# A change to a kernel

A Trainium2 kernel in Tile for eight cores. Each change is traced through the code before it is run; then its result is given, and at the end why.

## The inputs

From the reference program:

~~~python
kernel_name = 'mk_flamingo_gated_d1_seqx_r2_026acd'
~~~

The reference program's inputs, by name, type and shape, before any split over the cores:

~~~text
x: bfloat16 [2, 1024, 2048]
ctx_4096: bfloat16 [2, 2048, 2048]
g_xattn: bfloat16 [1]
g_ffn: bfloat16 [1]
L0_xattn_x1_scale: bfloat16 [1]
L0_xattn_x1_zp: bfloat16 [1]
L0_xattn_x2_scale: bfloat16 [1]
L0_xattn_x2_zp: bfloat16 [1]
L0_ffn_U: bfloat16 [2048, 512]
L0_ffn_S: bfloat16 [512]
L0_ffn_V: bfloat16 [2048, 512]
~~~

## The kernel

This version passes the check below.

~~~python
import concourse.bass as bass
import concourse.tile as tile
from concourse import mybir
from concourse.libnrt import get_dma_mask_from_physical, logical_to_physical_core_id
from concourse.masks import make_identity
F32 = mybir.dt.float32
BF16 = mybir.dt.bfloat16
F16 = mybir.dt.float16
ALU = mybir.AluOpType
ACT = mybir.ActivationFunctionType
ENG = mybir.EngineType
POOL = ENG.Pool
P = 128
D = 2048
TOK = 512
NT = TOK // P
KT = D // P
KH = KT // 2
C = 1024
NB = C // 512
CK = C // P
R = 512
RK = R // P
OFF = 1024.0
EPS = 1e-5
GROUPS = [list(range(8))]
def input_shard_spec():
    return {
        "x": ("core_a", "core_b", None),
        "ctx_4096": ("core_a", "core_b", "hbm"),
        "L0_ffn_U": ("hbm", ("core_a", "core_b")),
        "L0_ffn_V": (None, ("core_a", "core_b")),
        "L0_ffn_S": (("core_a", "core_b"),),
    }
def kernel(tc, ins, outs):
    nc = tc.nc
    x, ctx = ins["x"], ins["ctx_4096"]
    U, S, V = ins["L0_ffn_U"], ins["L0_ffn_S"], ins["L0_ffn_V"]
    out = outs[0]
    pid_sp = nc.sync.partition_id()
    pid_act = nc.scalar.partition_id()
    pid_dve = nc.vector.partition_id()
    is0 = nc.sync.snap(pid_sp == 0)
    row_sp = nc.sync.snap((pid_sp % 2) * P)
    hcol_sp = nc.sync.snap((pid_sp % 2) * C)
    kcol_sp = nc.sync.snap(((pid_sp // 2) % 2) * C)
    ocol_sp = nc.sync.snap(C - ((pid_sp // 2) % 2) * C)
    slot_act = nc.scalar.snap((pid_act % 2) * C)
    blk_act = nc.scalar.snap((pid_act // 2) * C)
    blk_dve = nc.vector.snap((pid_dve // 2) * C)
    vh_dve = nc.vector.snap((pid_dve % 2) * C)
    with (
        tc.tile_pool(name="const", bufs=1) as cp,
        tc.tile_pool(name="big", bufs=1) as bp,
        tc.tile_pool(name="stage", bufs=4) as sp,
        tc.tile_pool(name="work", bufs=2) as wp,
        tc.tile_pool(name="small", bufs=2) as mp,
        tc.tile_pool(name="pmm", bufs=4, space=bass.MemoryType.PSUM) as pmm,
        tc.tile_pool(name="ptr", bufs=2, space=bass.MemoryType.PSUM) as ptr,
        tc.tile_pool(name="ph", bufs=1, space=bass.MemoryType.PSUM) as ph,
    ):
        xo = [bp.tile([P, D], BF16, name=f"xo{j}") for j in range(2)]
        xr = [bp.tile([P, C], BF16, name=f"xr{t}") for t in range(NT)]
        q1T = [[bp.tile([P, 2 * KH * P], F16, name=f"q1T{j}_{f}") for f in range(2)] for j in range(2)]
        q2 = [bp.tile([P, C], F16, name=f"q2_{k}") for k in range(KT)]
        vf = bp.tile([P, KT * P], BF16, name="vf")
        vt = bp.tile([P, RK * CK * P], BF16, name="vt")
        ut = bp.tile([P, CK, P], BF16, name="ut")
        uT = bp.tile([P, RK * C], BF16, name="uT")
        recv = [bp.tile([P, 8, C], BF16, name=f"recv{t}") for t in range(NT)]
        peer = [bp.tile([P, R // 2 + 2], F32, name=f"peer{t}") for t in range(NT)]
        sc1 = cp.tile([P, 2], BF16, name="sc1")
        sc2 = cp.tile([P, 2], BF16, name="sc2")
        sc3 = cp.tile([P, 2], BF16, name="sc3")
        f1 = cp.tile([P, 4], F32, name="f1")
        f2 = cp.tile([P, 4], F32, name="f2")
        nz1 = cp.tile([P, 1], F32, name="nz1")
        th = cp.tile([P, 2], F32, name="th")
        coef = cp.tile([P, 2], F32, name="coef")
        sv = cp.tile([P, 1], BF16, name="sv")
        sg = cp.tile([P, 1], F32, name="sg")
        epst = cp.tile([P, 1], F32, name="epst")
        warm = cp.tile([P, 1], F32, name="warm")
        ident = cp.tile([P, P], F16, name="ident")
        identb = cp.tile([P, P], BF16, name="identb")
        ones = cp.tile([P, 1], F16, name="ones")
        onesb = cp.tile([P, 1], BF16, name="onesb")
        dummy = cp.tile([P, 512], F16, name="dummy")
        c_in = [None] * KH
        ps, xbs, x1s, sums_, x1Ts, pays, hss = {}, {}, {}, {}, {}, {}, {}
        def stats(j):
            st = mp.tile([P, 4, 6], F32, name="st")
            for i in range(4):
                nc.vector.bn_stats(st[:, i, :], xo[j][:, i * 512:(i + 1) * 512])
            mv = mp.tile([P, 2], F32, name="mv")
            nc.vector.bn_aggr(mv[:], st[:])
            rs = mp.tile([P, 3], F32, name="rs")
            nc.scalar.activation(rs[:, 0:1], mv[:, 1:2], ACT.Sqrt, bias=epst[:])
            return mv, rs
        def chain(mv, rs):
            nc.vector.reciprocal(rs[:, 0:1], rs[:, 0:1])
            nc.vector.tensor_tensor(rs[:, 1:2], rs[:, 0:1], f1[:, 2:3], op=ALU.mult)
            nc.vector.scalar_tensor_tensor(rs[:, 2:3], in0=mv[:, 0:1], scalar=rs[:, 1:2], in1=f1[:, 3:4], op0=ALU.mult, op1=ALU.subtract)
        def affine(k, act):
            if act:
                nc.scalar.activation(q2[k][:], c_in[k][:], ACT.Identity, scale=f2[:, 2:3], bias=f2[:, 3:4])
            else:
                nc.vector.tensor_scalar(q2[k][:], c_in[k][:], f2[:, 2:3], f2[:, 3:4], op0=ALU.mult, op1=ALU.add)
        def clip(dst):
            nc.vector.tensor_scalar(dst, dst, OFF, OFF + 255.0, op0=ALU.max, op1=ALU.min)
        def mm(t, k):
            if k == 0:
                ps[t] = [pmm.tile([P, 512], F32, name="mm") for _ in range(NB)]
            w = q1T[t // 2][k // KH][:, (t % 2) * C + (k % KH) * P:(t % 2) * C + (k % KH + 1) * P]
            for n in range(NB):
                nc.tensor.matmul(ps[t][n][:], lhsT=w, rhs=q2[k][:, n * 512:(n + 1) * 512], start=(k == 0), stop=(k == KT - 1))
        def rowsum(t):
            pr = ph.tile([P, 1], F32, name="pr")
            for k in range(KT):
                w = q1T[t // 2][k // KH][:, (t % 2) * C + (k % KH) * P:(t % 2) * C + (k % KH + 1) * P]
                nc.tensor.matmul(pr[:], lhsT=w, rhs=ones[:], start=(k == 0), stop=(k == KT - 1))
            bias = mp.tile([P, 1], F32, name="bias")
            nc.vector.tensor_tensor(bias[:], pr[:], coef[:, 1:2], op=ALU.mult)
            xbs[t] = wp.tile([P, C], F32, name="xb")
            nc.scalar.activation(xbs[t][:], xr[t][:], ACT.Identity, bias=bias[:])
        def evac1(t, n):
            if n == 0:
                x1s[t] = wp.tile([P, C], BF16, name="x1", bufs=3)
                sums_[t] = mp.tile([P, 2], F32, name="sums", bufs=3)
            sl = slice(n * 512, (n + 1) * 512)
            nc.vector.scalar_tensor_tensor(x1s[t][:, sl], in0=ps[t][n][:], scalar=coef[:, 0:1], in1=xbs[t][:, sl], op0=ALU.mult, op1=ALU.add, accum_out=sums_[t][:, n:n + 1])
        def tx1(t, n):
            if n == 0:
                x1Ts[t] = wp.tile([P, CK, P], BF16, name="x1T")
            pt = ptr.tile([P, 4, P], BF16, name="pt")
            for j in range(4):
                nc.tensor.transpose(pt[:, j, :], x1s[t][:, (n * 4 + j) * P:(n * 4 + j + 1) * P], identb[:])
            nc.scalar.copy(x1Ts[t][:, n * 4:(n + 1) * 4, :], pt[:])
        def ffn1(t):
            pay = wp.tile([P, R // 2 + 2], F32, name="pay")
            stat = pay[:, R // 2:]
            junk = wp.tile([P, C], BF16, name="junk", bufs=1)
            nc.scalar.activation(junk[:], x1s[t][:], ACT.Square, accum_out=stat[:, 1:2])
            nc.vector.tensor_tensor(stat[:, 0:1], sums_[t][:, 0:1], sums_[t][:, 1:2], op=ALU.add)
            hp = ph.tile([P, RK, P], F32, name="hp")
            for r in range(RK):
                for k in range(CK):
                    nc.tensor.matmul(hp[:, r, :], lhsT=vt[:, (r * CK + k) * P:(r * CK + k + 1) * P], rhs=x1Ts[t][:, k, :], start=(k == 0), stop=(k == CK - 1))
            nc.scalar.copy(pay[:, 0:R // 2].bitcast(BF16), hp[:].rearrange("p a b -> p (a b)"))
            pays[t] = pay
        with (
            tc.manual_schedule(engines={ENG.PE, ENG.DVE, ENG.Activation, ENG.SP, ENG.Pool}),
            tc.collective(
                replica_groups=GROUPS,
                shared_outs=[a[:] for a in recv + peer + q1T[0] + q1T[1] + q2[KH:] + [vt, uT]],
                sems=4 + KH + 2 + NT + 2 * NT,
            ) as cc,
        ):
            free_sems = list(cc.sems)
            def places(arm):
                chip = arm.logical - arm.logical % 8
                return arm.logical % 8, [logical_to_physical_core_id(chip + i, arm.node_id_4) for i in range(8)]
            def send(xors, fn, acquire):
                sem = free_sems.pop()
                total = None
                for arm in tc.SwitchCoreId([POOL], n=256):
                    r, phys = places(arm)
                    dst, src = fn(r)
                    for xo_ in xors:
                        mask = get_dma_mask_from_physical(phys[r], phys[r ^ xo_])
                        cc.remote_dma(dst, src, remote_sem=sem, pid=phys[r ^ xo_] % 8, routing_id=arm.pa.rid, dma_engine_mask=mask)
                    got = sum(get_dma_mask_from_physical(phys[r ^ xo_], phys[r]).bit_count() for xo_ in xors)
                    assert total in (None, got)
                    total = got
                cc.wait_inc(sem, total, acquire=acquire)
            def gather(t, sl):
                sem = free_sems.pop()
                for arm in tc.SwitchCoreId([POOL], n=256):
                    r, phys = places(arm)
                    masks = [get_dma_mask_from_physical(phys[i], phys[0]) for i in range(8)]
                    if r == 0:
                        cc.wait_inc(sem, sum(m.bit_count() for m in masks[1:]), acquire=[recv[t][:, 1:, sl]])
                    else:
                        cc.remote_dma(recv[t][:, r, sl], recv[t][:, 0, sl], remote_sem=sem, pid=phys[0] % 8, routing_id=arm.pa.rid, dma_engine_mask=masks[r])
            def qpiece(j, f, rs):
                q = wp.tile([P, C], F16, name="q")
                nc.vector.tensor_scalar(q[:], xo[j][:, f * C:(f + 1) * C], rs[:, 1:2], rs[:, 2:3], op0=ALU.mult, op1=ALU.subtract)
                clip(q[:])
                return q
            def tpiece(j, f, q):
                pt = ptr.tile([P, KH * P], F16, name="pt")
                for i in range(KH):
                    nc.tensor.transpose(pt[:, i * P:(i + 1) * P], q[:, i * P:(i + 1) * P], ident[:])
                nc.scalar.activation(q1T[j][f][:, bass.ds(slot_act, C)], pt[:], ACT.Identity, bias=nz1[:])
            def spiece(j, f):
                def fn(r):
                    s = (r % 2) * C
                    return (q1T[j][f][:, s:s + C],) * 2
                send([1], fn, [q1T[j][f][:]])
            def squant(k):
                send([2], lambda r: (q2[KH + k][:], q2[k][:]), [q2[KH + k][:]])
            def exch(t):
                send([1], lambda r: (peer[t][:], pays[t][:]), [peer[t][:]])
                hs = wp.tile([P, R], BF16, name="hs")
                nc.vector.tensor_tensor(hs[:], pays[t][:, 0:R // 2].bitcast(BF16), peer[t][:, 0:R // 2].bitcast(BF16), op=ALU.add)
                tot = mp.tile([P, 4], F32, name="tot")
                nc.vector.tensor_tensor(tot[:, 0:2], pays[t][:, R // 2:], peer[t][:, R // 2:], op=ALU.add)
                nc.vector.tensor_scalar(tot[:, 0:2], tot[:, 0:2], 1.0 / D, None, op0=ALU.mult)
                nc.vector.tensor_tensor(tot[:, 2:3], tot[:, 0:1], tot[:, 0:1], op=ALU.mult)
                nc.vector.tensor_tensor(tot[:, 2:3], tot[:, 1:2], tot[:, 2:3], op=ALU.subtract)
                nc.scalar.activation(tot[:, 2:3], tot[:, 2:3], ACT.Sqrt, bias=epst[:])
                nc.vector.reciprocal(tot[:, 3:4], tot[:, 2:3])
                hss[t] = (hs, tot[:, 3:4])
            o = out.rearrange("a (b t p) (h n c) -> t n p (a b) h c", b=2, p=P, h=2, n=NB)
            def ffn2(t, n):
                hs, rstd = hss[t]
                po = pmm.tile([P, 512], F32, name="mm")
                sl = slice(n * 512, (n + 1) * 512)
                for r in range(RK):
                    nc.tensor.matmul(po[:], lhsT=hs[:, r * P:(r + 1) * P], rhs=uT[:, r * C + n * 512:r * C + (n + 1) * 512], start=(r == 0), stop=(r == RK - 1))
                nc.vector.scalar_tensor_tensor(recv[t][:, 0, sl], in0=po[:], scalar=rstd, in1=x1s[t][:, sl], op0=ALU.mult, op1=ALU.add)
                gather(t, sl)
                for h in range(2):
                    nc.sync.dma_start(out=o[t, n, :, :, h], in_=recv[t][:, h::2, sl], cond=is0)
            nc.scalar.dma_start(out=sc1[:, 0:1], in_=ins["L0_xattn_x1_scale"][:].partition_broadcast(P))
            nc.scalar.dma_start(out=sc1[:, 1:2], in_=ins["L0_xattn_x1_zp"][:].partition_broadcast(P))
            nc.scalar.dma_start(out=sc2[:, 0:1], in_=ins["L0_xattn_x2_scale"][:].partition_broadcast(P))
            nc.scalar.dma_start(out=sc2[:, 1:2], in_=ins["L0_xattn_x2_zp"][:].partition_broadcast(P))
            nc.scalar.dma_start(out=sc3[:, 0:1], in_=ins["g_xattn"][:].partition_broadcast(P))
            nc.scalar.dma_start(out=sc3[:, 1:2], in_=ins["g_ffn"][:].partition_broadcast(P))
            def load_xo(j):
                for f, col in enumerate((kcol_sp, ocol_sp)):
                    nc.sync.dma_start(out=xo[j][:, f * C:(f + 1) * C], in_=x[0, bass.ds(row_sp + 2 * P * j, P), bass.ds(col, C)])
            def load_c(k):
                c_in[k] = sp.tile([P, C], BF16, name="c_in")
                nc.sync.dma_start(out=c_in[k][:], in_=ctx[0, k * P:(k + 1) * P, :])
            load_xo(0)
            for k in range(KH):
                load_c(k)
            nc.sync.dma_start(out=vf[:].rearrange("p (k r) -> p k r", r=P), in_=V.rearrange("(k p) r -> p k r", p=P))
            nc.sync.dma_start(out=ut[:], in_=U.rearrange("(k p) r -> p k r", p=P))
            nc.sync.dma_start(out=sv[:], in_=S.rearrange("(p o) -> p o", o=1))
            load_xo(1)
            for t in range(NT):
                nc.sync.dma_start(out=xr[t][:], in_=x[0, t * P:(t + 1) * P, bass.ds(hcol_sp, C)])
            nc.vector.memset(dummy[:], 0.0)
            nc.vector.memset(epst[:], EPS)
            make_identity(nc, ident[:])
            make_identity(nc, identb[:])
            nc.gpsimd.memset(ones[:], 1.0)
            nc.gpsimd.memset(onesb[:], 1.0)
            nc.scalar.activation(warm[:], epst[:], ACT.Sqrt)
            wps = ph.tile([P, 512], F32, name="hp")
            for _ in range(12):
                nc.tensor.matmul(wps[:], lhsT=dummy[:, 0:P], rhs=dummy[:], start=True, stop=True)
            mv, rs = stats(0)
            nc.vector.tensor_copy(f1[:, 0:2], sc1[:])
            nc.vector.tensor_copy(f2[:, 0:2], sc2[:])
            nc.vector.reciprocal(f1[:, 2:3], f1[:, 0:1])
            nc.vector.reciprocal(f2[:, 2:3], f2[:, 0:1])
            nc.vector.tensor_scalar(f1[:, 3:4], f1[:, 1:2], OFF, None, op0=ALU.add)
            nc.vector.tensor_scalar(f2[:, 3:4], f2[:, 1:2], OFF, None, op0=ALU.add)
            chain(mv, rs)
            nc.vector.tensor_scalar(nz1[:], f1[:, 3:4], -1.0, None, op0=ALU.mult)
            affine(1, True)
            qa = qpiece(0, 0, rs)
            tpiece(0, 0, qa)
            affine(0, False)
            qb = qpiece(0, 1, rs)
            tpiece(0, 1, qb)
            spiece(0, 0)
            clip(q2[0][:])
            squant(0)
            clip(q2[1][:])
            squant(1)
            spiece(0, 1)
            affine(3, True)
            affine(2, False)
            affine(4, False)
            clip(q2[2][:])
            squant(2)
            clip(q2[3][:])
            squant(3)
            affine(5, True)
            clip(q2[4][:])
            squant(4)
            affine(6, False)
            clip(q2[5][:])
            squant(5)
            affine(7, True)
            clip(q2[6][:])
            squant(6)
            clip(q2[7][:])
            squant(7)
            nc.scalar.activation(th[:], sc3[:], ACT.Tanh)
            nc.scalar.activation(warm[:], epst[:], ACT.Sqrt)
            nc.vector.tensor_tensor(coef[:, 0:1], f1[:, 0:1], f2[:, 0:1], op=ALU.mult)
            for k in range(KH):
                mm(0, k)
                mm(1, k)
            mv1, rs1 = stats(1)
            nc.vector.tensor_tensor(coef[:, 0:1], coef[:, 0:1], th[:, 0:1], op=ALU.mult)
            nc.vector.tensor_tensor(sg[:], sv[:], th[:, 1:2], op=ALU.mult)
            chain(mv1, rs1)
            nc.vector.scalar_tensor_tensor(coef[:, 1:2], in0=coef[:, 0:1], scalar=-1.0, in1=f2[:, 3:4], op0=ALU.mult, op1=ALU.mult)
            qa = qpiece(1, 0, rs1)
            qb = qpiece(1, 1, rs1)
            mm(0, 8)
            mm(1, 8)
            pc = ph.tile([P, 1], F32, name="pr")
            for k in range(KT):
                nc.tensor.matmul(pc[:], lhsT=vf[:, k * P:(k + 1) * P], rhs=onesb[:], start=(k == 0), stop=(k == KT - 1))
            cmb = cp.tile([P, P], BF16, name="cmb")
            nc.vector.tensor_scalar(cmb[:], pc[:].to_broadcast([P, P]), 1.0 / D, None, op0=ALU.mult)
            mm(0, 9)
            mm(1, 9)
            pb = ph.tile([P, P], F32, name="hp")
            nc.tensor.matmul(pb[:], lhsT=cmb[:], rhs=identb[:], start=True, stop=True)
            cmr = cp.tile([P, P], BF16, name="cmr")
            nc.scalar.copy(cmr[:], pb[:])
            nc.vector.tensor_tensor(
                vt[:, bass.ds(blk_dve, C)].rearrange("p (k r) -> p k r", r=P),
                vf[:, bass.ds(vh_dve, C)].rearrange("p (k r) -> p k r", r=P),
                cmr[:].unsqueeze(1).to_broadcast([P, CK, P]), op=ALU.subtract)
            pt = ptr.tile([P, CK * P], BF16, name="pt")
            for j in range(CK):
                nc.tensor.transpose(pt[:, j * P:(j + 1) * P], ut[:, j, :], identb[:])
            nc.scalar.activation(uT[:, bass.ds(blk_act, C)], pt[:], ACT.Copy, scale=sg[:])
            def block(buf):
                def fn(r):
                    s = (r // 2) * C
                    return (buf[:, s:s + C],) * 2
                send([2, 4, 6], fn, [buf[:]])
            mm(0, 10)
            mm(1, 10)
            tpiece(1, 0, qa)
            mm(0, 11)
            mm(1, 11)
            tpiece(1, 1, qb)
            spiece(1, 0)
            spiece(1, 1)
            block(vt)
            block(uT)
            rowsum(0)
            rowsum(1)
            for k in range(12, 16):
                mm(0, k)
            for k in range(12, 16):
                mm(1, k)
            for n in range(2):
                evac1(0, n)
            def mms(t, a, b):
                for k in range(a, b):
                    mm(t, k)
            mms(2, 0, 2)
            for n in range(2):
                evac1(1, n)
            tx1(0, 0)
            tx1(0, 1)
            mms(2, 2, 4)
            ffn1(0)
            exch(0)
            mms(2, 4, 8)
            tx1(1, 0)
            tx1(1, 1)
            mms(2, 8, 10)
            ffn2(0, 0)
            ffn2(0, 1)
            mms(2, 10, 12)
            ffn1(1)
            exch(1)
            rowsum(2)
            mms(2, 12, 16)
            evac1(2, 0)
            evac1(2, 1)
            ffn2(1, 0)
            ffn2(1, 1)
            mms(3, 0, 2)
            tx1(2, 0)
            tx1(2, 1)
            mms(3, 2, 4)
            ffn1(2)
            exch(2)
            rowsum(3)
            mms(3, 4, 10)
            ffn2(2, 0)
            ffn2(2, 1)
            mms(3, 10, 16)
            evac1(3, 0)
            tx1(3, 0)
            evac1(3, 1)
            tx1(3, 1)
            ffn1(3)
            exch(3)
            ffn2(3, 0)
            ffn2(3, 1)
~~~

## The check

Each version is built for the chip and then run in the instruction-level simulator with its race detector on. The run must end, and the outputs must be finite and agree with the reference within bounds. A version can fail by a data race, a semaphore race, a deadlock, NaN or inf, wrong values, a read of memory that it has not written, or a refusal by the build. The simulator fills memory that was never written with NaN and refuses most reads of bytes that still belong to an earlier tile. Tile gives a tile its slot at its first write; tiles of one tag take their slots in the order in which the code first writes them, while other ready work may be reordered; a deadlock over slots is found when the kernel is built.

## Change 1, to the kernel above

~~~diff
--- before.py
+++ after.py
@@ -52,7 +52,7 @@
     with (
         tc.tile_pool(name="const", bufs=1) as cp,
         tc.tile_pool(name="big", bufs=1) as bp,
-        tc.tile_pool(name="stage", bufs=4) as sp,
+        tc.tile_pool(name="stage", bufs=6) as sp,
         tc.tile_pool(name="work", bufs=2) as wp,
         tc.tile_pool(name="small", bufs=2) as mp,
         tc.tile_pool(name="pmm", bufs=4, space=bass.MemoryType.PSUM) as pmm,
@@ -137,7 +137,7 @@
                 nc.tensor.transpose(pt[:, j, :], x1s[t][:, (n * 4 + j) * P:(n * 4 + j + 1) * P], identb[:])
             nc.scalar.copy(x1Ts[t][:, n * 4:(n + 1) * 4, :], pt[:])
         def ffn1(t):
-            pay = wp.tile([P, R // 2 + 2], F32, name="pay")
+            pay = wp.tile([P, R // 2 + 2], F32, name="pay", bufs=NT)
             stat = pay[:, R // 2:]
             junk = wp.tile([P, C], BF16, name="junk", bufs=1)
             nc.scalar.activation(junk[:], x1s[t][:], ACT.Square, accum_out=stat[:, 1:2])
@@ -153,35 +153,46 @@
             tc.collective(
                 replica_groups=GROUPS,
                 shared_outs=[a[:] for a in recv + peer + q1T[0] + q1T[1] + q2[KH:] + [vt, uT]],
-                sems=4 + KH + 2 + NT + 2 * NT,
+                sems=4 + KH + 2 + NT + 2 * NT + 1,
             ) as cc,
         ):
-            free_sems = list(cc.sems)
+            *free_sems, done = cc.sems
             def places(arm):
                 chip = arm.logical - arm.logical % 8
                 return arm.logical % 8, [logical_to_physical_core_id(chip + i, arm.node_id_4) for i in range(8)]
+            tally = []
+            def settle(aps):
+                for arm in tc.SwitchCoreId([POOL], n=256):
+                    cc.wait_inc(done, sum(c.get(arm.logical % 8, 0) for c in tally), acquire_for_writing=aps, block_collective=True)
             def send(xors, fn, acquire):
                 sem = free_sems.pop()
-                total = None
+                total, count = None, {}
+                tally.append(count)
                 for arm in tc.SwitchCoreId([POOL], n=256):
                     r, phys = places(arm)
                     dst, src = fn(r)
+                    bits = 0
                     for xo_ in xors:
                         mask = get_dma_mask_from_physical(phys[r], phys[r ^ xo_])
-                        cc.remote_dma(dst, src, remote_sem=sem, pid=phys[r ^ xo_] % 8, routing_id=arm.pa.rid, dma_engine_mask=mask)
+                        cc.remote_dma(dst, src, remote_sem=sem, pid=phys[r ^ xo_] % 8, routing_id=arm.pa.rid, dma_engine_mask=mask, local_sem=done)
+                        bits += mask.bit_count()
+                    assert count.setdefault(r, bits) == bits
                     got = sum(get_dma_mask_from_physical(phys[r ^ xo_], phys[r]).bit_count() for xo_ in xors)
                     assert total in (None, got)
                     total = got
                 cc.wait_inc(sem, total, acquire=acquire)
             def gather(t, sl):
                 sem = free_sems.pop()
+                count = {}
+                tally.append(count)
                 for arm in tc.SwitchCoreId([POOL], n=256):
                     r, phys = places(arm)
                     masks = [get_dma_mask_from_physical(phys[i], phys[0]) for i in range(8)]
                     if r == 0:
                         cc.wait_inc(sem, sum(m.bit_count() for m in masks[1:]), acquire=[recv[t][:, 1:, sl]])
                     else:
-                        cc.remote_dma(recv[t][:, r, sl], recv[t][:, 0, sl], remote_sem=sem, pid=phys[0] % 8, routing_id=arm.pa.rid, dma_engine_mask=masks[r])
+                        cc.remote_dma(recv[t][:, r, sl], recv[t][:, 0, sl], remote_sem=sem, pid=phys[0] % 8, routing_id=arm.pa.rid, dma_engine_mask=masks[r], local_sem=done)
+                        assert count.setdefault(r, masks[r].bit_count()) == masks[r].bit_count()
             def qpiece(j, f, rs):
                 q = wp.tile([P, C], F16, name="q")
                 nc.vector.tensor_scalar(q[:], xo[j][:, f * C:(f + 1) * C], rs[:, 1:2], rs[:, 2:3], op0=ALU.mult, op1=ALU.subtract)
@@ -251,7 +262,7 @@
             nc.gpsimd.memset(onesb[:], 1.0)
             nc.scalar.activation(warm[:], epst[:], ACT.Sqrt)
             wps = ph.tile([P, 512], F32, name="hp")
-            for _ in range(12):
+            for _ in range(20):
                 nc.tensor.matmul(wps[:], lhsT=dummy[:, 0:P], rhs=dummy[:], start=True, stop=True)
             mv, rs = stats(0)
             nc.vector.tensor_copy(f1[:, 0:2], sc1[:])
@@ -394,3 +405,4 @@
             exch(3)
             ffn2(3, 0)
             ffn2(3, 1)
+            settle([a[:] for a in q2[:KH] + q1T[0] + q1T[1] + [vt, uT] + recv] + [pays[t][:] for t in range(NT)])
~~~

### Trace

1. The diff in order.
   - Pool `stage`: `bufs=4` becomes 6 (tag `c_in`, [128,1024] BF16).
   - Tag `pay` in pool `work`: 2 slots become `bufs=NT`, which is 4.
   - `sems=` grows by 1, and `*free_sems, done = cc.sems` sets the last semaphore aside.
   - New `tally` and `settle`; `send` and `gather` add `local_sem=done` to each `cc.remote_dma` and record counts.
   - Warm-up matmuls: 12 become 20, into `wps` (tag `hp`).
   - The end of the kernel calls `settle` over the sources of all remote DMAs.

2. Space, in bytes per partition, with small tiles rounded up to 128.
   - `big`: xo 8192, xr 8192, q1T 4·4096 = 16384, q2 16·2048 = 32768, vf 4096, vt 8192, ut 2048, uT 8192, recv 4·16384 = 65536, peer 4·1152 = 4608. Sum 158208.
   - `const`: dummy 1024, four [128,128] 16-bit tiles 1024, about thirteen small ones 1664. Sum 3712.
   - `stage`: 6·2048 = 12288.
   - `work`: q 4096, xb 8192, x1 6144, x1T 4096, junk 2048, pay 4·1152 = 4608, hs 2048. Sum 31232.
   - `small`: about 1664.
   - Total 207104. The Trainium skill (SBUF) gives about 208 KiB usable, or 212992. About 5.8 KB remain, so the kernel fits. PSUM tiles are unchanged: 4 banks `mm`, 2 `pt`, 2 in `ph` (`pr`, `hp`), eight in all.

3. `c_in` rotation. Loads k = 0..5 take six fresh slots. Loads 6 and 7 take the slots of `c_in[0]`, released after `affine(0, False)` on DVE, and of `c_in[1]`, released after `affine(1, True)` on ACT, in the order in which the two come free. Could SP, which issues loads 6 and 7 before `vf`, `ut`, `sv`, `load_xo(1)` and `xr`, block something that affine 0 needs? `affine(0)` needs `c_in[0]` and `f2`, the latter from `sc2` on the ACT queue. The DVE work ahead of it needs `xo[0]`, `f1`, `epst` and the Sqrt into `rs` on ACT. `xo[0]` is loaded first on SP. Nothing there needs a later SP load, so no cycle forms.

4. `pay` rotation. `ffn1(0)` to `ffn1(3)` each make one `pay`; with four slots none is reused. That matters because `settle` names `pays[t][:]` for every t at the end. With two slots, `pays[0]` and `pays[1]` would hold both until `settle`, and the `pay` of `ffn1(2)` would wait for one that cannot come free: a slot deadlock when the kernel is built. With four, all are still live, and each is written by `ffn1` before `exch` reads it.

5. Semaphore count. `sems` = 4 + 8 + 2 + 4 + 8 + 1 = 27. Unpacking leaves 26 in `free_sems`. Pops: `spiece` 4, `squant` 8, `block` 2, `exch` 4, `gather` 4·2 = 8, giving 26. The list is emptied exactly, and `done` is never popped as a remote semaphore.

6. The value waited on `done`. Every `send` appends a `count` dict holding, for rank r, the sum of `mask.bit_count()` over its destinations. The mask is the one passed to that very `remote_dma`, so it is the sender's own count, not the receiver's `got`. For rank 3: `spiece` 4 DMAs, `squant` 8, `block` 3 + 3, `exch` 4, `gather` 8, 30 in all, each with its own mask. For rank 0: 22, and `c.get(arm.logical % 8, 0)` supplies 0 for gathers, where rank 0 issues none. The sum is evaluated inside `settle`, after all dicts are filled, since `settle` is called last.

7. Can the new asserts fire? `count.setdefault(r, bits) == bits` runs over up to 256 arms, comparing the same r on different chips. For a single xor, the sender's mask from r to r^xo is the receiver's `got` of rank r^xo. The existing assert `total in (None, got)` already makes that one number on all arms. For `block` and the gathers the equality asks that bit counts be alike between chips for the same logical pair. `get_dma_mask_from_physical` is not printed, so this stays a small residue.

8. Could `done` be met by a wrong set of increments? Many DMAs in flight share it, and the Trainium skill (DMA) warns that an intermediate value of a shared semaphore does not tell which transfer landed. There is only one wait on `done`, at the total of all increments that rank issues. It can only be met when every one has arrived, so no other subset satisfies it. No clear of `done` is written.

9. Do increments come short? The remote side already counts one increment per mask bit (`cc.wait_inc(sem, total...)`), and `local_sem` is counted by the same bits. How the builder drives the local side is not printed.

10. Is the acquire list right? Sources: `squant` reads `q2[k]`, k < 8, which is `q2[:KH]`; `spiece` reads `q1T`; `block` reads `vt` and `uT`; `exch` reads `pays`; `gather` reads `recv[t][:, 0, sl]`. All are listed. Taking them for writing also makes Pool wait for local readers, such as matmuls on `q1T` and the SP output DMAs of `recv`.

11. Does that close a cycle? Pool waits last of all: `settle` follows `ffn2(3, 1)`, and no printed engine instruction follows it. The SP stores wait on the gather acquires, which precede `settle` on Pool. On rank 0 the peers' gathers finish without needing rank 0's `settle`. Remote writes into `q1T`, `vt`, `uT` and `recv` were acquired by earlier waits, so none is in flight there.

12. Warm-up. Twenty matmuls, each `start=True, stop=True`, rewrite `wps` and nobody reads it. The next `hp` tile, `pb`, is also written by PE, and the skill (PSUM) states that matmuls complete in program order. `dummy` is memset first.

13. Weighing. The riskiest new access is the single wait on `done` at the summed per-rank counts. It closes because `bits` uses the same `mask` as the DMA and `settle` runs after every append. Residual doubt lies in the asserts across chips and unprinted `wait_inc` options. No fault is found; the forecast is a pass.

Verdict before the run: it passes the check (chance of passing: 84 in 100).

### Result

The version passed the check.

## Why change 1 passed

A near version deadlocked:

~~~text
concourse.bass_interp.DeadlockException: Deadlock detected!
 Core 1 deadlocked waiting for Sem97 (barrier_Pool_Activation_PE_DVE_SP_release), sem=0 is_ge 1 in instruction I-18646
 Core 1 deadlocked waiting for Sem97 (barrier_Pool_Activation_PE_DVE_SP_release), sem=0 is_ge 1 in instruction I-18648
~~~

From that version to this one:

~~~diff
--- before.py
+++ after.py
@@ -161,20 +161,21 @@
                 chip = arm.logical - arm.logical % 8
                 return arm.logical % 8, [logical_to_physical_core_id(chip + i, arm.node_id_4) for i in range(8)]
-            tally = {}
-            def note(arm_key, mask):
-                tally[arm_key] = tally.get(arm_key, 0) + mask.bit_count()
+            tally = []
             def settle(aps):
                 for arm in tc.SwitchCoreId([POOL], n=256):
-                    cc.wait_inc(done, tally[arm.logical], acquire_for_writing=aps, block_collective=True)
+                    cc.wait_inc(done, sum(c.get(arm.logical % 8, 0) for c in tally), acquire_for_writing=aps, block_collective=True)
             def send(xors, fn, acquire):
                 sem = free_sems.pop()
-                total = None
+                total, count = None, {}
+                tally.append(count)
                 for arm in tc.SwitchCoreId([POOL], n=256):
                     r, phys = places(arm)
                     dst, src = fn(r)
+                    bits = 0
                     for xo_ in xors:
                         mask = get_dma_mask_from_physical(phys[r], phys[r ^ xo_])
                         cc.remote_dma(dst, src, remote_sem=sem, pid=phys[r ^ xo_] % 8, routing_id=arm.pa.rid, dma_engine_mask=mask, local_sem=done)
-                        note(arm.logical, mask)
+                        bits += mask.bit_count()
+                    assert count.setdefault(r, bits) == bits
                     got = sum(get_dma_mask_from_physical(phys[r ^ xo_], phys[r]).bit_count() for xo_ in xors)
                     assert total in (None, got)
@@ -183,4 +184,6 @@
             def gather(t, sl):
                 sem = free_sems.pop()
+                count = {}
+                tally.append(count)
                 for arm in tc.SwitchCoreId([POOL], n=256):
                     r, phys = places(arm)
@@ -190,5 +193,5 @@
                     else:
                         cc.remote_dma(recv[t][:, r, sl], recv[t][:, 0, sl], remote_sem=sem, pid=phys[0] % 8, routing_id=arm.pa.rid, dma_engine_mask=masks[r], local_sem=done)
-                        note(arm.logical, masks[r])
+                        assert count.setdefault(r, masks[r].bit_count()) == masks[r].bit_count()
             def qpiece(j, f, rs):
                 q = wp.tile([P, C], F16, name="q")
~~~

The easiest place to break is the total that Pool waits for on `done`. In this version each `send` or `gather` owns one `count`, filled by `assert count.setdefault(r, bits) == bits`, or in `gather` by the same test on `masks[r].bit_count()`. That line is idempotent: however many arms show a rank, its bits enter once, and `settle` sums one entry per transfer.

The near version kept `tally[arm_key] = tally.get(arm_key, 0) + mask.bit_count()`, keyed by `arm.logical`, adding on every arm visited. If each `arm.logical` appeared once per loop, its sums would equal this version's, since the asserts held; the two programs would then wait for the same numbers. One deadlocked, so some `arm.logical` must recur over the arms, and the core was asked for more increments than it issues.

With `block_collective=True` the `wait_inc` really runs as a wait on Pool. A total above the increments that arrive is never met, so Pool does not reach the closing barrier, which fits Core 1 waiting for `barrier_Pool_Activation_PE_DVE_SP_release`; the message does not name the `done` wait itself. `settle` can still name every `pays[t]` because `pay` has `bufs=NT`, so none of its slots is reused.

The trace in hindsight. Step 6 decided the pass; step 7 quotes the `setdefault` test but sees only "the same r on different chips", not one logical id recurring. Step 13's reason is not enough: the near version also counts the mask passed to the DMA and calls `settle` last, yet it deadlocked. The wait closes because each rank's bits enter once per transfer.

Step 2, "about thirteen small ones 1664": there are fourteen, 1792 on its own padding; `const` is 3840, the total 207232, leaving about 5,600 bytes. It still fits.

Step 11, "which precede `settle` on Pool": the gathers' `wait_inc` lacks `block_collective`, so it executes nothing on Pool; the SP stores carry that wait. "so none is in flight there" fails likewise: gathers may still be landing in rank 0's `recv` when Pool reaches `settle`.

Step 10's "makes Pool wait for local readers" was a guess; `acquire_for_writing=` makes this core's later writes of those buffers wait for the count, not Pool for local readers. Steps 7 and 9 rested on unprinted functions; the pass settles their doubts in the simulator.

To carry over. When a blocking wait's total is tallied in Python while looping over switch arms, check that each core's increments enter once even if an arm's key recurs; a plain addition per arm can ask for more than the core issues.
